# A change to a kernel

A Trainium2 kernel in raw Bass. Each change is traced through the code before it is run; then its result is given, and at the end why.

## The kernel

This version passes the check below. Parts that the changes do not touch are left out, as marked.

~~~python
from contextlib import ExitStack
import concourse.bass as bass
from concourse import mybir
ALU = mybir.AluOpType
ACT = mybir.ActivationFunctionType
F32 = mybir.dt.float32
BF16 = mybir.dt.bfloat16
I32 = mybir.dt.int32
U32 = mybir.dt.uint32
AX_X = mybir.AxisListType.X
P = 128
NEG = -1.0e30
LN_EPS = 1e-5
NORM_EPS = 1e-6
def build(nc, x, ctx_in, ik, ib, fk, fb, w_router, w_gate, w_up, w_down, consts, out):
    B, S, D = x.shape
    NH = ik.shape[1]
    HD = D // NH
    H1 = HD + 1
    CH = S // P
    NT = B * CH
    G = D // P
    HG = P // HD
    E = w_gate.shape[0]
    T = B * S
    C = -(-5 * T // (4 * E))
    SLOTS = E * C
    ROW = D + 4
# ... lines 29 to 36 stand in the diff
    out_rows = out.rearrange("b s d -> (b s) d")
    out_t = out.rearrange("b (c p) d -> p (b c) d", p=P)
    with ExitStack() as stack:
        def sb(name, shape, dt=F32):
            return stack.enter_context(nc.sbuf_tensor(name, shape, dt))
        def psum(name, shape, dt=F32):
# ... lines 43 to 45 left out
        W = sb("W", [P, NSLOT, 3, G, D])
        Wflat = W[:].rearrange("p s m g d -> p s (m g d)")
        rowsX = sb("rowsX", [P, NT, ROW])
        ctxN = sb("ctxN", [P, NT, D])
# ... lines 50 to 52 left out
        xn = sb("xn", [P, 2, D])
        st1 = sb("st1", [P, NT, 6])
        mv1 = sb("mv1", [P, NT, 2])
        ve = sb("ve", [P, 4, NH * H1 + CW - H1])
        vp = sb("vp", [P, 2, NH, H1])
        carried = sb("carried", [P, NH, H1])
        hs = sb("hs", [P, 4, NH, H1])
        sq = sb("sq", [P, 2, NH, HD])
        qm = sb("qm", [P, 2, G, HG, P])
        xt = sb("xt", [P, 2, D])
        xtT = sb("xtT", [P, 2, G, P])
        base = sb("base", [P, 2, D])
# ... lines 65 to 67 left out
        chdec = sb("chdec", [P, B * G, 2])
        small = sb("small", [P, 6, 2, NH])
        st2 = sb("st2", [P, 2, 6])
        bcoef = sb("bcoef", [P, 2, 2, 2])
        gsb = sb("gsb", [P, CH * 2 * B * NH])
        logits = sb("logits", [P, CH, E])
        lwork = sb("lwork", [P, 4, CH, E])
        hot = sb("hot", [P, B, CH, E], BF16)
        hotsum = sb("hotsum", [P, E], BF16)
        hotpart = sb("hotpart", [P, E], BF16)
        rsm = sb("rsm", [P, 8, CH])
        slot = sb("slot", [P, NT], U32)
        wg_in = sb("wg_in", [P, 3 * G, 2, NH])
        wg = sb("wg", [P, 2 * G, CW])
        wr = sb("wr", [P, G, CW])
        bias = sb("bias", [2 * B * NH, 1])
# ... lines 84 to 87 left out
        ident = cst[:, 0:P]
# ... lines 89 to 91 left out
        bgmask = cst[:, o:o + B * G]; o += B * G
        rev = cst[:, o:o + E]; o += E
        tri_f = cst[:, o:o + 2 * P]; o += 2 * P
        neghalf = cst[:, o:o + 2 * NH]; o += 2 * NH
        assert o == NC
        tri, ones = cstb[:, 0:P], cstb[:, P:2 * P]
        R = B * NH
# ... lines 99 to 111 left out
        ext = cut(2 * D).rearrange("p (e r) -> p e r", e=2)
        ebase = cut(4 * D).rearrange("p (e r) -> p e r", e=4)
        eout = cut(4 * D).rearrange("p (e r) -> p e r", e=4)
        extT = cut(2 * G * CW).rearrange("p (e g c) -> p e g c", e=2, g=G)
        esil = cut(2 * G * C).rearrange("p (e g c) -> p e g c", e=2, g=G)
        ehT = cut(2 * G * C).rearrange("p (e g c) -> p e g c", e=2, g=G)
        pq = psum("pq", [P, 4, 512])
        pown = psum("pown", [P, 512])
        pearly = psum("pearly", [P, 512])
        pstate = psum("pstate", [P, 512])
        pmisc = psum("pmisc", [P, 512])
# ... lines 123 to 130 stand in the diff
        cst_in, par_in, par_in2 = sem("cst_in"), sem("par_in"), sem("par_in2")
        w_in = [sem(f"w_in{s}") for s in range(NSLOT)]
        init_set, init_out = sem("init_set"), sem("init_out")
        cstb_set, ones_set = sem("cstb_set"), sem("ones_set")
        ln1_ready, xn_ready, tr1_ready, qk_copied = sem("ln1_ready"), sem("xn_ready"), sem("tr1_ready"), sem("qk_copied")
        rstd1_ready = sem("rstd1_ready")
# ... lines 137 to 141 left out
        m_ready, m_in = sem("m_ready"), [sem(f"m_in{b}") for b in range(B)]
        tokT_done, tok_ready, chsel_ready, chdec_done, chdec_ready = (
            sem("tokT_done"), sem("tok_ready"), sem("chsel_ready"), sem("chdec_done"), sem("chdec_ready"))
        mb_raw, mb_ready = sem("mb_raw"), sem("mb_ready")
        ve_ready, vp_ready = sem("ve_ready"), sem("vp_ready")
        scores_done, exp_done, c_ready = sem("scores_done"), sem("exp_done"), sem("c_ready")
        own_done, early_done, state_done, state_ready = (
            sem("own_done"), sem("early_done"), sem("state_done"), sem("state_ready"))
        fresh_ready, carried_ready, hs_ready = sem("fresh_ready"), sem("carried_ready"), sem("hs_ready")
        sq_ready, z_ready, r_ready = sem("sq_ready"), sem("z_ready"), sem("r_ready")
        norm_step, var_ready, rstd_ready, xt_ready = (
            sem("norm_step"), sem("var_ready"), sem("rstd_ready"), sem("xt_ready"))
        base_ready = sem("base_ready")
        base_out = [sem(f"base_out{i}") for i in range(2)]
        xtT_done, xtT_ready, log_done, log_ready = sem("xtT_done"), sem("xtT_ready"), sem("log_done"), sem("log_ready")
        route_step, lexp_in, lexp_ready, hot_ready, cnt_done, slot_ready = (
            sem("route_step"), sem("lexp_in"), sem("lexp_ready"), sem("hot_ready"), sem("cnt_done"), sem("slot_ready"))
        cnt_read = sem("cnt_read")
        rows_out = sem("rows_out")
# ... lines 161 to 164 left out
        idset, e_pad = sem("idset"), sem("e_pad")
        zeros_set, wg_ready = sem("zeros_set"), sem("wg_ready")
        qm_in = [sem(f"qm_in{i}") for i in range(2)]
        coef_ready = sem("coef_ready")
# ... lines 169 to 174 left out
        def _(sp):
            for b in range(B):
                sp.dma_start(rowsX[:, b * CH:(b + 1) * CH, 0:D], x_t[:, b * CH:(b + 1) * CH, :]).then_inc(x_in[b], 16)
# ... lines 178 to 180 left out
                if b == 0:
                    with nc.allow_non_contiguous_dma(reason="small parameters"):
                        for i, kern in enumerate((ik, fk)):
                            sp.dma_start(wg_in[:, :, i, :], kern.rearrange("(a p) h -> p a h", p=P)).then_inc(par_in, 16)
            with nc.allow_non_contiguous_dma(reason="small parameters"):
                sp.wait_ge(zeros_set, 1)
                sp.dma_start(wr[:, :, 0:E], w_router.rearrange("(g p) e -> p g e", p=P)).then_inc(par_in2, 16)
                for i, bb in enumerate((ib, fb)):
                    for r in range(B):
                        lo = (i * B + r) * NH
                        sp.dma_start(bias[lo:lo + NH, :], bb.rearrange("(h a) -> h a", a=1)).then_inc(par_in2, 16)
            sp.wait_ge(init_set, 2)
            k = SLOTS // P
            sp.dma_start(xbuf.rearrange("(p k) r -> p k r", k=k),
                         xinit[:].unsqueeze(1).broadcast_to([P, k, ROW])).then_inc(init_out, 16)
# ... lines 196 to 201 left out
            def store_base(n):
                sp.wait_ge(base_ready, n + 1)
                sp.dma_start(out_t[:, n, :], base[:, n % 2, :]).then_inc(base_out[n % 2], 16)
            def spread_queries(n):
# ... lines 206 to 210 left out
                for h in range(HG):
                    r = slice(h * HD, (h + 1) * HD)
# ... lines 213 to 216 left out
            for b in range(B):
# ... lines 218 to 229 left out
            def load_rows(q):
                sp.dma_start(erow[0:C, 4 * q % NR:4 * q % NR + 4, :],
                             xbuf[4 * q * C:4 * (q + 1) * C, :].rearrange("(e c) r -> c e r", c=C)
                             ).then_inc(erow_in[q % 4], 16)
            sp.wait_ge(rows_out, 16 * NT)
            for q in range(NR // 4):
                load_rows(q)
            for e in range(E):
                if e % 4 == 3 and e // 4 + NR // 4 < E // 4:
# ... lines 239 to 241 left out
                if e + NSLOT < E:
                    sp.wait_ge(e_y, e + 1)
                    load_expert(e + NSLOT)
            for i in range(4):
                sp.wait_ge(e_stored[i], 16 * (E // 4))
        @block.gpsimd
        def _(pool):
            nc.gpsimd.memset(xinit[:], 0.0).then_inc(init_set, 1)
            pool.wait_ge(init_set, 1)
            nc.gpsimd.iota(xinit[:, D + 3:D + 4].bitcast(I32), pattern=[[0, 1]], base=T,
                           channel_multiplier=0).then_inc(init_set, 1)
            nc.gpsimd.iota(rowsX[:, :, D + 3].bitcast(I32), pattern=[[P, NT]], base=0,
                           channel_multiplier=1).then_inc(idset, 1)
            nc.gpsimd.memset(wr[:], 0.0).then_inc(zeros_set, 1)
# ... lines 256 to 259 left out
            for b in range(B):
                pool.wait_ge(ln1_ready, b + 1)
                v = mv1[:, b * CH:(b + 1) * CH, 1]
                nc.gpsimd.tensor_tensor(v, v, neghalf[:, 0:CH], ALU.pow).then_inc(rstd1_ready, 1)
            def broadcast_m(n, s):
                b, c = divmod(n, CH)
                pool.wait_ge(m_in[b], 16)
                if n >= 4:
# ... lines 268 to 274 stand in the diff
                nc.gpsimd.partition_broadcast(v, m_seq[32 * b:32 * b + 1, :, c, :], channels=P).then_inc(mb_raw, 1)
                pool.wait_ge(mb_raw, n + 1)
                nc.gpsimd.affine_select(out=v, in_=v, compare_op=ALU.is_ge, fill=NEG, base=0,
                                        pattern=[[0, NH], [1, P]], channel_multiplier=-1).then_inc(mb_ready, 1)
            def values(n):
                b, c = divmod(n, CH)
# ... lines 281 to 284 left out
                nc.gpsimd.tensor_tensor(vp[:, n_state(n) % 2],
                                        ve[:, n % 4, 0:NH * H1].rearrange("p (h d) -> p h d", h=NH), w,
                                        ALU.mult).then_inc(vp_ready, 1)
            pool.wait_ge(ones_set, 2)
            pool.wait_ge(zeros_set, 2)
# ... lines 290 to 322 stand in the diff
                if e < E:
                    pool.wait_ge(e_xt, e + 1)
                    if e >= 4:
                        pool.wait_ge(e_out, e - 3)
                    nc.gpsimd.tensor_tensor(ebase[0:C, e % 4, :], erow[0:C, e % NR, 0:D], ext[0:C, e % 2, :],
                                            ALU.add).then_inc(e_base, 1)
                d = e - 2
                if d >= 0:
                    pool.wait_ge(e_out, d + 1)
                    nc.gpsimd.indirect_dma_start(
                        out=out_rows, out_offset=bass.IndirectOffsetOnAxis(
                            ap=erow[0:C, d % NR, D + 3:D + 4].bitcast(U32), axis=0),
                        in_=eout[0:C, d % 4, :], in_offset=None, bounds_check=T - 1,
                        oob_is_err=False).then_inc(e_stored[d % 4], 16)
        @block.scalar
        def _(act):
            for n in range(NT):
                act.wait_ge(tr1_ready, n + 1)
                nc.scalar.copy(qkT[:, :, chunk(n)],
                               pq[:, n % 4, :].rearrange("p (a t) -> p a t", t=P)).then_inc(qk_copied, 1)
# ... lines 343 to 345 left out
            nc.scalar.activation(logf[0:R, :], logf[0:R, :], ACT.Exp, scale=-1.0).then_inc(act_gate, 1)
            act.wait_ge(act_gate, 2)
            nc.scalar.activation(logf[0:R, :], logf[0:R, :], ACT.Ln, bias=1.0).then_inc(softplus_ready, 1)
            act.wait_ge(args_ready, 1)
            nc.scalar.activation(args[0:3 * R, :], args[0:3 * R, :], ACT.Exp).then_inc(exps_ready, 1)
            act.wait_ge(tokT_done, 1)
            nc.scalar.copy(tok[:], pstate[:].rearrange("p (c r) -> p c r", c=CH)).then_inc(tok_ready, 1)
            act.wait_ge(tok_ready, 1)
            def values(n):
# ... lines 355 to 359 left out
                nc.scalar.copy(ve[:, n % 4, 0:NH * H1].rearrange("p (h d) -> p h d", h=NH)[:, :, 0:HD],
                               ctxN[:, n, :].rearrange("p (h d) -> p h d", h=NH)).then_inc(ve_ready, 1)
            act.wait_ge(ones_set, 1)
            def decay_of(n):
                b, c = divmod(n, CH)
                act.wait_ge(mb_ready, n + 1)
                for h in range(NH):
                    v = decay[:, n % 4, h * P:(h + 1) * P]
# ... lines 368 to 410 stand in the diff
                    act.wait_ge(e_h, e - 1)
                nc.scalar.activation(esil[:, e % 2],
                                     pq[:, e % 2, 0:G * CW].rearrange("p (g c) -> p g c", g=G)[:, :, 0:C],
                                     ACT.Silu).then_inc(e_sil, 1)
        @block.tensor
        def _(pe):
            def gates(n):
                pe.wait_ge(qk_copied, n + 1)
                for i in range(2 * G):
                    last = nc.tensor.matmul(pown[:, n * 2 * NH:n * 2 * NH + CW], qkT[:, i, chunk(n)], wg[:, i, :],
                                            start=(i == 0), stop=(i == 2 * G - 1))
                last.then_inc(gates_done, 1)
            pe.wait_ge(cst_in, 16)
            for n in range(NT):
# ... lines 425 to 429 left out
                for i in range(2 * G):
                    src = xn[:, n % 2, i * P:(i + 1) * P] if i < G else ctxN[:, n, (i - G) * P:(i - G + 1) * P]
                    last = nc.tensor.transpose(pq[:, n % 4, i * P:(i + 1) * P], src, ident)
                last.then_inc(tr1_ready, 1)
# ... lines 434 to 439 left out
            for c in range(CH):
                last = nc.tensor.transpose(pearly[0:2 * R, chunk(c)], gsb[:, c * 2 * R:(c + 1) * 2 * R], ident)
            last.then_inc(gatesT_done, 1)
            pe.wait_ge(exps_ready, 1)
            pe.wait_ge(args_ready, 2)
            for c in range(CH):
                last = nc.tensor.transpose(pstate[:, chunk(c)], args[:, chunk(c)], ident)
            last.then_inc(tokT_done, 1)
            pe.wait_ge(chsel_ready, 1)
            nc.tensor.matmul(pmisc[:, 0:2 * B * G], headrow[R:2 * R, :], gsb[R:2 * R, 0:2 * B * G],
                             start=True, stop=True).then_inc(chdec_done, 1)
            def scores(n):
                pe.wait_ge(qm_in[n % 2], 16 * HG * (n // 2 + 1))
                if n >= 2:
                    pe.wait_ge(c_ready, n - 1)
                for g in range(G):
                    last = nc.tensor.matmul(pq[:, 2 * (n % 2) + g, :], kT[:, g, chunk(n)],
                                            qm[:, n % 2, g].rearrange("p h i -> p (h i)"), start=True, stop=True)
                last.then_inc(scores_done, 1)
            def outputs(n):
                c = n % CH
                if c > 0:
                    pe.wait_ge(state_ready, n_state(n - 1))
                    if n_state(n - 1) > 1:
                        pe.wait_ge(carried_ready, n_state(n - 1) - 1)
                    for g in range(G):
                        w = HG * H1
                        last = nc.tensor.matmul(early[:, g * w:(g + 1) * w], qT[:, g, chunk(n)],
                                                state[:, n_state(n - 1) % 2, g, :], start=True, stop=True)
                    last.then_inc(early_done, 1)
                pe.wait_ge(c_ready, n + 1)
                pe.wait_ge(ve_ready, n + 1)
                if n == 0:
                    pe.wait_ge(gates_copied, 1)
                else:
                    pe.wait_ge(hs_ready, n)
                for h in range(NH):
                    last = nc.tensor.matmul(pown[:, h * H1:h * H1 + CW], decay[:, n % 4, h * P:(h + 1) * P],
                                            ve[:, n % 4, h * H1:h * H1 + CW], start=True, stop=True)
                last.then_inc(own_done, 1)
            def state_sum(n):
# ... lines 481 to 484 left out
                else:
                    pe.wait_ge(tok_ready, 1)
                w = HG * H1
                for g in range(G):
                    last = nc.tensor.matmul(pstate[:, g * w:(g + 1) * w], ctxN[:, n, g * P:(g + 1) * P],
# ... lines 490 to 535 stand in the diff
                    pe.wait_ge(e_xtT, e - 1)
                bank = (pown, pearly)[e % 2]
                v = ext[0:C, e % 2, :].rearrange("c (p g) -> c g p", g=G)
                for g in range(G):
                    last = nc.tensor.transpose(bank[:, g * C:(g + 1) * C], v[:, g, :], ident[0:C, 0:C])
                last.then_inc(e_xtT_done, 1)
            def e_gate_up(e):
# ... lines 543 to 548 left out
                for m in range(2):
                    for j in range(G):
                        o_ = pq[:, e % 2, (m * G + j) * CW:(m * G + j + 1) * CW]
                        for g in range(G):
                            w = W[:, s, m, g, :].rearrange("p (m j) -> p j m", j=G)[:, j, :]
                            last = nc.tensor.matmul(o_, w, extT[:, e % 2, g, :], start=(g == 0), stop=(g == G - 1))
                last.then_inc(e_gu, 1)
            def e_down(e):
# ... lines 557 to 559 left out
                for j in range(G):
                    last = nc.tensor.matmul(pq[0:C, 2 + e % 2, 0:D], ehT[:, e % 2, j, :], W[:, e % NSLOT, 2, j, :],
                                            start=(j == 0), stop=(j == G - 1))
                last.then_inc(e_y, 1)
            e_transpose(0)
            for e in range(E):
                if e + 1 < E:
# ... lines 567 to 570 left out
            e_down(E - 1)
        @block.vector
        def _(dve):
            V = nc.vector
            V.memset(wg[:], 0.0).then_inc(wg_ready, 1)
            V.memset(hotsum[:], 0.0).then_inc(cstb_set, 1)
            def xn_of(b):
                dve.wait_ge(rstd1_ready, b + 1)
                for n in range(b * CH, (b + 1) * CH):
                    if n >= 2:
                        dve.wait_ge(tr1_ready, n - 1)
                    V.tensor_scalar(xn[:, n % 2, :], rowsX[:, n, 0:D], mv1[:, n, 0:1], mv1[:, n, 1:2],
                                    ALU.subtract, ALU.mult).then_inc(xn_ready, 1)
            for b in range(B):
                dve.wait_ge(x_in[b], 16)
                for n in range(b * CH, (b + 1) * CH):
                    V.bn_stats(st1[:, n, :], rowsX[:, n, 0:D]).then_inc(gate_step, 1)
# ... lines 588 to 605 left out
            xn_of(B - 1)
            gs = [B * (2 * CH + 1)]
# ... lines 608 to 612 left out
            for c in range(CH):
                last = V.tensor_copy(gsb[:, c * 2 * R:(c + 1) * 2 * R].rearrange("p (g b h) -> p g b h", g=2, b=B),
                                     pgate[:, c])
            last.then_inc(gates_copied, 1)
            dve.wait_ge(gatesT_done, 1)
            dve.wait_ge(par_in2, 16 * (1 + 2 * B))
            V.tensor_scalar(gates_sb[0:2 * R, :], pearly[0:2 * R, :], bias[:, 0:1], None,
# ... lines 620 to 641 left out
            sel = gsb[R:2 * R, 0:2 * B * G].rearrange("p (g k) -> p g k", k=2)
            V.tensor_tensor(sel, bgmask[R:2 * R, :].unsqueeze(2).broadcast_to([R, B * G, 2]),
                            A[R:2 * R, 1:3, P - 1:P].rearrange("p a b -> p b a").broadcast_to([R, B * G, 2]),
                            ALU.mult).then_inc(chsel_ready, 1)
            dve.wait_ge(chdec_done, 1)
            V.tensor_copy(chdec[:], pmisc[:, 0:2 * B * G].rearrange("p (g k) -> p g k", k=2)).then_inc(chdec_ready, 1)
            dve.wait_ge(tok_ready, 1)
            dve.wait_ge(chdec_ready, 1)
            def decay_scores(n):
                dve.wait_ge(scores_done, n + 1)
                dve.wait_ge(exp_done, n + 1)
                V.scalar_tensor_tensor(out=decay[:, n % 4, :],
                                       in0=pq[:, 2 * (n % 2):2 * (n % 2) + 2, :].rearrange("p g i -> p (g i)"),
                                       scalar=float(HD) ** -0.5, in1=decay[:, n % 4, :],
                                       op0=ALU.mult, op1=ALU.mult).then_inc(c_ready, 1)
            def combine(n):
                b, c = divmod(n, CH)
                if n >= 4:
                    dve.wait_ge(norm_step, n // 2 - 1)
                ow = own.rearrange("p (h d) -> p h d", h=NH)
                if c > 0:
                    w = tok[:, c, R + b * NH:R + (b + 1) * NH].unsqueeze(2).broadcast_to([P, NH, H1])
                    dve.wait_ge(early_done, n_state(n - 1))
                    V.tensor_tensor(carried[:], early.rearrange("p (h d) -> p h d", h=NH), w,
                                    ALU.mult).then_inc(carried_ready, 1)
                    dve.wait_ge(carried_ready, n_state(n - 1))
                    dve.wait_ge(own_done, n + 1)
                    V.tensor_tensor(hs[:, n % 4], ow, carried[:], ALU.add).then_inc(hs_ready, 1)
                else:
                    dve.wait_ge(own_done, n + 1)
                    V.tensor_copy(hs[:, n % 4], ow).then_inc(hs_ready, 1)
            def normalizer(q):
                b, c = divmod(2 * q, CH)
                dve.wait_ge(hs_ready, 2 * q + 2)
                total = hs[:, 2 * (q % 2):2 * (q % 2) + 2, :, HD]
                n0 = small[:, 0]
                link(V.scalar_tensor_tensor(out=n0, in0=total, scalar=-1.0, in1=total, op0=ALU.mult, op1=ALU.max))
                link(V.tensor_tensor(n0, n0, tok[:, c:c + 2, 2 * R + b * NH:2 * R + (b + 1) * NH], ALU.max))
                link(V.tensor_scalar(n0, n0, NORM_EPS, None, ALU.add))
                link(V.tensor_tensor(n0, n0, n0, ALU.mult))
                dve.wait_ge(sq_ready, q + 1)
                link(V.tensor_reduce(small[:, 1], sq[:], AX_X, ALU.add))
                if q >= 2:
                    dve.wait_ge(r_ready, q - 1)
                V.scalar_tensor_tensor(out=small[:, 2 + q % 2], in0=n0, scalar=1e-6, in1=small[:, 1],
                                       op0=ALU.mult, op1=ALU.add).then_inc(z_ready, 1)
# ... lines 688 to 692 left out
            def update_state(n):
# ... lines 694 to 708 left out
                for g in range(G):
                    last = V.scalar_tensor_tensor(out=state[:, k % 2, g, :], in0=state[:, (k - 1) % 2, g, :],
                                                  scalar=chdec[:, b * G + g, c - 1:c], in1=fresh[:, g * w:(g + 1) * w],
                                                  op0=ALU.mult, op1=ALU.add)
                last.then_inc(state_ready, 1)
            def residual(q):
                dve.wait_ge(r_ready, q + 1)
                r = small[:, 4 + q % 2].rearrange("p c h -> p (c h)").unsqueeze(2).broadcast_to([P, 2 * NH, HD])
                hv = hs[:, 2 * (q % 2):2 * (q % 2) + 2].rearrange("p c h d -> p (c h) d")[:, :, 0:HD]
                V.tensor_tensor(hv, hv, r, ALU.mult).then_inc(norm_step, 1)
                dve.wait_ge(norm_step, q + 1)
                xv = rowsX[:, 2 * q:2 * q + 2, 0:D]
                x3 = xv.rearrange("p c (h d) -> p c h d", h=NH)
                link(V.tensor_tensor(x3, x3, hs[:, 2 * (q % 2):2 * (q % 2) + 2, :, 0:HD], ALU.add))
                V.bn_stats(st2[:, 0, :], xv[:, 0])
                link(V.bn_stats(st2[:, 1, :], xv[:, 1]))
                V.bn_aggr(rowsX[:, 2 * q, D:D + 2], st2[:, 0, :])
                link(V.bn_aggr(rowsX[:, 2 * q + 1, D:D + 2], st2[:, 1, :]))
                v = rowsX[:, 2 * q:2 * q + 2, D + 1]
                V.tensor_scalar(v, v, LN_EPS, None, ALU.add).then_inc(var_ready, 1)
            def norm_x1(q):
                dve.wait_ge(rstd_ready, q + 1)
                if q >= 1:
                    dve.wait_ge(xtT_done, 2 * q)
                for n in (2 * q, 2 * q + 1):
                    V.tensor_scalar(xt[:, n % 2, :], rowsX[:, n, 0:D], rowsX[:, n, D:D + 1],
                                    rowsX[:, n, D + 1:D + 2], ALU.subtract, ALU.mult).then_inc(xt_ready, 1)
                if q >= 2:
                    dve.wait_ge(base_ready, 2 * q - 2)
                mean, rstd = (rowsX[:, 2 * q:2 * q + 2, D + i] for i in range(2))
                V.tensor_scalar(bcoef[:, q % 2, :, 0], rstd, 1.0, None, ALU.add)
                V.scalar_tensor_tensor(out=bcoef[:, q % 2, :, 1], in0=mean, scalar=-1.0, in1=rstd,
                                       op0=ALU.mult, op1=ALU.mult).then_inc(coef_ready, 1)
            def choose(b):
                dve.wait_ge(log_ready, (b + 1) * CH)
                mx, g3, fm = rsm[:, 0, :], rsm[:, 1, :], rsm[:, 2, :]
                def wide(v):
                    return v.unsqueeze(2).broadcast_to([P, CH, E])
                link(V.tensor_reduce(mx, logits[:], AX_X, ALU.max))
                V.tensor_tensor(lwork[:, 0], logits[:], wide(mx), ALU.subtract).then_inc(lexp_in, 1)
                dve.wait_ge(lexp_in, b + 1)
                link(V.scalar_tensor_tensor(out=lwork[:, 2], in0=lwork[:, 0], scalar=0.0,
                                            in1=rev.unsqueeze(1).broadcast_to([P, CH, E]), op0=ALU.is_ge, op1=ALU.mult))
                link(V.tensor_reduce(fm, lwork[:, 2], AX_X, ALU.max))
                link(V.tensor_tensor(hot[:, b], lwork[:, 2], wide(fm), ALU.is_equal))
                V.engine_nop().then_inc(hot_ready, 1)
                dve.wait_ge(lexp_ready, b + 1)
                link(V.tensor_reduce(g3, lwork[:, 1], AX_X, ALU.add))
                link(V.reciprocal(rowsX[:, b * CH:(b + 1) * CH, D + 2], g3))
            def place(b):
                fm, pos, over, sl = (rsm[:, i, :] for i in range(2, 6))
                dve.wait_ge(cnt_done, b + 1)
                V.tensor_tensor(lwork[:, 3], cnt_ps.rearrange("p (t e) -> p t e", t=CH), hot[:, b],
                                ALU.mult).then_inc(cnt_read, 1)
                dve.wait_ge(cnt_read, b + 1)
                link(V.tensor_reduce(pos, lwork[:, 3], AX_X, ALU.add))
                link(V.tensor_scalar(over, pos, float(C), float(2 * SLOTS), ALU.is_ge, ALU.mult))
                link(V.scalar_tensor_tensor(out=sl, in0=fm, scalar=-float(C), in1=pos, op0=ALU.mult, op1=ALU.add))
                link(V.tensor_tensor(sl, sl, over, ALU.add))
                V.tensor_scalar(slot[:, b * CH:(b + 1) * CH], sl, float(E * C), None, ALU.add).then_inc(slot_ready, 1)
                if b + 1 < B:
                    with nc.allow_low_precision(reason="counts up to 16 are exact in bfloat16"):
# ... lines 771 to 793 stand in the diff
                if e >= 2:
                    dve.wait_ge(e_xtT_done, e - 1)
                    dve.wait_ge(e_base, e - 1)
                r = erow[0:C, e % NR, :]
                V.tensor_scalar(ext[0:C, e % 2, :], r[:, 0:D], r[:, D:D + 1], r[:, D + 1:D + 2],
                                ALU.subtract, ALU.mult).then_inc(e_xt, 1)
# ... lines 800 to 805 left out
            def e_mul(e):
# ... lines 807 to 809 left out
                V.tensor_tensor(ehT[:, e % 2],
                                pq[:, e % 2, G * CW:2 * G * CW].rearrange("p (g c) -> p g c", g=G)[:, :, 0:C],
                                esil[:, e % 2], ALU.mult).then_inc(e_h, 1)
            def e_combine(e):
# ... lines 814 to 817 left out
                V.scalar_tensor_tensor(out=eout[0:C, e % 4, :], in0=pq[0:C, 2 + e % 2, 0:D],
                                       scalar=erow[0:C, e % NR, D + 2:D + 3], in1=ebase[0:C, e % 4, :],
                                       op0=ALU.mult, op1=ALU.add).then_inc(e_out, 1)
            dve.wait_ge(own_done, NT)
            V.memset(extT[:, :, :, C:CW], 0.0).then_inc(e_pad, 1)
# ... lines 823 to 825 left out
            for e in range(E):
                if e + 1 < E:
                    e_evac(e + 1)
                if e + 2 < E:
# ... lines 830 to 833 left out
            e_combine(E - 1)
_INS = ['x', 'ctx_1024', 'L0_xattn_igate_kernel', 'L0_xattn_igate_bias', 'L0_xattn_fgate_kernel',
        'L0_xattn_fgate_bias', 'L0_ffn_w_router', 'L0_ffn_w_gate', 'L0_ffn_w_up', 'L0_ffn_w_down']
def shape_constants(B, D, NH, E):
    import numpy as np
    HD = D // NH
    G, HG, H1 = D // P, P // HD, HD + 1
    R = B * NH
    p = np.arange(P)
    ident = np.eye(P)
    head = np.repeat(np.arange(HG), H1)
    blockmask = np.tile((p[:, None] // HD == head[None, :]) * HD ** -0.5, (1, G))
    r = p - R
    headrow = (r[:, None] % HG == p[None, :] // HD) * 1.0
    bgmask = (r[:, None] // HG == np.arange(B * G)[None, :]) * 1.0
    rev = np.tile(E - np.arange(E), (P, 1))
    before = (p[:, None] < p[None, :]) * 1.0
    return np.concatenate([ident, blockmask, headrow, bgmask, rev, before, np.ones((P, P)),
                           np.full((P, 2 * NH), -0.5)], axis=1).astype(np.float32)
def kernel(**inputs):
# ... lines 854 to 859 left out
    for name in _INS:
        a = _np.ascontiguousarray(inputs[name])
        arrays[f"in_{name}_dram"] = a
        args.append(nc.dram_tensor(f"in_{name}_dram", a.shape, _mybir.dt.from_np(a.dtype), kind="ExternalInput").ap())
# ... lines 864 to 866 left out
    args.append(nc.dram_tensor("in_consts_dram", c.shape, _mybir.dt.from_np(c.dtype), kind="ExternalInput").ap())
    args.append(nc.dram_tensor("out_0_dram", (b, s, d), _mybir.dt.float32, kind="ExternalOutput").ap())
# ... lines 869 to 871 left out
~~~

## The check

Each version is built for the chip and then run in the instruction-level simulator with its race detector on. The run must end, and the outputs must be finite and agree with the reference within bounds. A version can fail by a data race, a semaphore race, a deadlock, NaN or inf, wrong values, a read of memory that it has not written, or a refusal by the build. The simulator fills memory that was never written with NaN and refuses most reads of bytes that still belong to an earlier tile. The race detector takes semaphore waits and drains, with what follows from them, as order. Queue order serves between TensorE's matmuls and transposes, except in the row-tile case below; on another engine it does not order a compute instruction's write after an earlier compute instruction's read, whatever the distance. It also counts as data races, when nothing orders them, two engines on one PSUM bank and 32-partition quadrant, reads included; two matmuls from different row tiles of one tiling mode into one bank and quadrant; and two Pool instructions in which different Q7 cores both read or both write the same 16 partitions, the cores being counted from each operand's start partition. A wait on an engine's compute instruction covers its earlier compute instructions. Most reads of SBUF or PSUM bytes last written under another tensor's name are refused, padding included.

## Change 1, to the kernel above

~~~diff
--- before.py
+++ after.py
@@ -29,8 +29,7 @@
     CW = 96
     NSLOT = 11
     LAG = 5
-    ROUTED = LAG + 1
-    STEPS = NT + ROUTED + 1
+    CHOSEN = LAG + CH
     xbuf = nc.dram_tensor("xbuf", [SLOTS, ROW], F32).ap()
     x_t = x.rearrange("b (c p) d -> p (b c) d", p=P)
     ctx_t = ctx_in.rearrange("b (c p) d -> p (b c) d", p=P)
@@ -123,8 +122,10 @@
         pgate = pown[:, 0:NT * 2 * NH].rearrange("p (b c g h) -> p c g b h", b=B, c=CH, g=2)
         own = pown[:, 0:NH * H1]
         early = pearly[:, 0:NH * H1]
-        xtT_ps = pmisc[:, 0:G * P]
-        log_ps = pmisc[:, 256:256 + CW]
+        def xtT_ps(n):
+            return (pmisc if n <= NT - LAG else pq[:, n % 4])[:, 0:G * P]
+        def log_ps(n):
+            return (pmisc if n <= NT - LAG else pq[:, n % 4])[:, G * P:G * P + CW]
         cnt_ps = pmisc[:, 256 + CW:256 + CW + CH * E]
         x_in = [sem(f"x_in{b}") for b in range(B)]
         c_in = [sem(f"c_in{b}") for b in range(B)]
@@ -268,7 +269,7 @@
                     pool.wait_ge(own_done, n - 3)
                 for signal, count in ((mb_ready, n), (vp_ready, n_state(s) if s >= 0 and n > 1 else 0),
                                       (r_ready, (s - 1) // 2), (rstd_ready, (s - 2) // 2),
-                                      (rows_out, 16 * CH * ((s - 1 - ROUTED) // CH))):
+                                      (rows_out, 16 * CH * ((s - 3 - LAG) // CH))):
                     if count > 0:
                         pool.wait_ge(signal, count)
                 v = decay[:, n % 4, :].rearrange("p (h i) -> p h i", i=P)
@@ -290,33 +291,40 @@
             broadcast_m(0, 0)
             broadcast_m(1, 0)
             pool.wait_ge(tok_ready, 1)
-            for s in range(STEPS):
-                if s < NT and s % CH < CH - 1:
+            def scatter_rows(b):
+                pool.wait_ge(slot_ready, b + 1)
+                if b == 0:
+                    pool.wait_ge(init_out, 16)
+                    pool.wait_ge(idset, 1)
+                for n in range(b * CH, (b + 1) * CH):
+                    nc.gpsimd.indirect_dma_start(
+                        out=xbuf, out_offset=bass.IndirectOffsetOnAxis(ap=slot[:, n:n + 1], axis=0),
+                        in_=rowsX[:, n, :], in_offset=None, bounds_check=SLOTS - 1,
+                        oob_is_err=False).then_inc(rows_out, 16)
+            def head_scale(q):
+                pool.wait_ge(z_ready, q + 1)
+                nc.gpsimd.tensor_tensor(small[:, 4 + q % 2].rearrange("p c h -> p (c h)"),
+                                        small[:, 2 + q % 2].rearrange("p c h -> p (c h)"), neghalf,
+                                        ALU.pow).then_inc(r_ready, 1)
+            def row_scale(q):
+                pool.wait_ge(var_ready, q + 1)
+                v = rowsX[:, 2 * q:2 * q + 2, D + 1]
+                nc.gpsimd.tensor_tensor(v, v, neghalf[:, 0:2], ALU.pow).then_inc(rstd_ready, 1)
+            for s in range(NT):
+                if s % CH < CH - 1:
                     values(s)
                 if s + 2 < NT:
                     broadcast_m(s + 2, s)
-                if s >= ROUTED + CH and (s - ROUTED) % CH == 0 and (s - ROUTED) // CH <= B:
-                    b = (s - ROUTED) // CH - 1
-                    pool.wait_ge(slot_ready, b + 1)
-                    if b == 0:
-                        pool.wait_ge(init_out, 16)
-                        pool.wait_ge(idset, 1)
-                    for n in range(b * CH, (b + 1) * CH):
-                        nc.gpsimd.indirect_dma_start(
-                            out=xbuf, out_offset=bass.IndirectOffsetOnAxis(ap=slot[:, n:n + 1], axis=0),
-                            in_=rowsX[:, n, :], in_offset=None, bounds_check=SLOTS - 1,
-                            oob_is_err=False).then_inc(rows_out, 16)
-                if s % 2 == 0 and 2 <= s <= NT:
-                    q = (s - 2) // 2
-                    pool.wait_ge(z_ready, q + 1)
-                    nc.gpsimd.tensor_tensor(small[:, 4 + q % 2].rearrange("p c h -> p (c h)"),
-                                            small[:, 2 + q % 2].rearrange("p c h -> p (c h)"), neghalf,
-                                            ALU.pow).then_inc(r_ready, 1)
-                if s % 2 == 1 and 3 <= s <= NT + 1:
-                    q = (s - 3) // 2
-                    pool.wait_ge(var_ready, q + 1)
-                    v = rowsX[:, 2 * q:2 * q + 2, D + 1]
-                    nc.gpsimd.tensor_tensor(v, v, neghalf[:, 0:2], ALU.pow).then_inc(rstd_ready, 1)
+                if s >= CHOSEN + 2 and (s - CHOSEN - 2) % CH == 0:
+                    scatter_rows((s - CHOSEN - 2) // CH)
+                if s % 2 == 0 and s >= 2:
+                    head_scale((s - 2) // 2)
+                if s % 2 == 1 and s >= 3:
+                    row_scale((s - 3) // 2)
+            head_scale(NT // 2 - 1)
+            row_scale(NT // 2 - 1)
+            scatter_rows(B - 2)
+            scatter_rows(B - 1)
             for i in range(2):
                 pool.wait_ge(base_out[i], 16 * NT // 2)
             for e in range(E + 2):
@@ -368,43 +376,68 @@
                     last = nc.scalar.activation(v, v, ACT.Exp,
                                                 bias=tok[:, c, 3 * R + b * NH + h:3 * R + b * NH + h + 1])
                 last.then_inc(exp_done, 1)
+            def squares(q):
+                act.wait_ge(hs_ready, 2 * q + 2)
+                if q >= 1:
+                    act.wait_ge(z_ready, q)
+                nc.scalar.activation(sq[:], hs[:, 2 * (q % 2):2 * (q % 2) + 2, :, 0:HD], ACT.Square,
+                                     scale=float(HD) ** -0.5).then_inc(sq_ready, 1)
+            def copy_x1(n):
+                act.wait_ge(xtT_done, n + 1)
+                if n >= 2:
+                    act.wait_ge(log_done, n - 1)
+                nc.scalar.copy(xtT[:, n % 2], xtT_ps(n).rearrange("p (g t) -> p g t", g=G)).then_inc(xtT_ready, 1)
+            def base_rows(n):
+                act.wait_ge(coef_ready, n // 2 + 1)
+                if n >= 2:
+                    act.wait_ge(base_out[n % 2], 16 * (n // 2))
+                nc.scalar.activation(base[:, n % 2, :], rowsX[:, n, 0:D], ACT.Identity,
+                                     bias=bcoef[:, n // 2 % 2, n % 2, 1:2],
+                                     scale=bcoef[:, n // 2 % 2, n % 2, 0:1]).then_inc(base_ready, 1)
+            def copy_logits(n):
+                act.wait_ge(log_done, n + 1)
+                if n >= CH and n % CH == 0:
+                    act.wait_ge(hot_ready, n // CH)
+                nc.scalar.copy(logits[:, n % CH, :], log_ps(n)[:, 0:E]).then_inc(log_ready, 1)
+            def exp_logits(b):
+                act.wait_ge(lexp_in, b + 1)
+                nc.scalar.activation(lwork[:, 1], lwork[:, 0], ACT.Exp).then_inc(lexp_ready, 1)
             values(0)
             values(1)
             decay_of(0)
-            for s in range(STEPS):
+            for s in range(NT):
                 if s + 1 < NT:
                     decay_of(s + 1)
                 if s + 2 < NT:
                     values(s + 2)
-                n = s - LAG
-                if 0 <= n < NT:
-                    act.wait_ge(log_done, n + 1)
-                    if n >= CH and n % CH == 0:
-                        act.wait_ge(hot_ready, n // CH)
-                    nc.scalar.copy(logits[:, n % CH, :], log_ps[:, 0:E]).then_inc(log_ready, 1)
-                if s % 2 == 0 and 2 <= s <= NT:
-                    q = (s - 2) // 2
-                    act.wait_ge(hs_ready, 2 * q + 2)
-                    if q >= 1:
-                        act.wait_ge(z_ready, q)
-                    nc.scalar.activation(sq[:], hs[:, 2 * (q % 2):2 * (q % 2) + 2, :, 0:HD], ACT.Square,
-                                         scale=float(HD) ** -0.5).then_inc(sq_ready, 1)
-                n = s - 4
-                if 0 <= n < NT:
-                    act.wait_ge(xtT_done, n + 1)
-                    if n >= 2:
-                        act.wait_ge(log_done, n - 1)
-                    nc.scalar.copy(xtT[:, n % 2], xtT_ps.rearrange("p (g t) -> p g t", g=G)).then_inc(xtT_ready, 1)
-                    act.wait_ge(coef_ready, n // 2 + 1)
-                    if n >= 2:
-                        act.wait_ge(base_out[n % 2], 16 * (n // 2))
-                    nc.scalar.activation(base[:, n % 2, :], rowsX[:, n, 0:D], ACT.Identity,
-                                         bias=bcoef[:, n // 2 % 2, n % 2, 1:2],
-                                         scale=bcoef[:, n // 2 % 2, n % 2, 0:1]).then_inc(base_ready, 1)
-                if s >= LAG and (s - LAG) % CH == CH - 1 and (s - LAG) // CH < B:
-                    b = (s - LAG) // CH
-                    act.wait_ge(lexp_in, b + 1)
-                    nc.scalar.activation(lwork[:, 1], lwork[:, 0], ACT.Exp).then_inc(lexp_ready, 1)
+                if s >= LAG:
+                    copy_x1(s - LAG)
+                    base_rows(s - LAG)
+                if s >= CHOSEN and (s - CHOSEN) % CH == 0:
+                    exp_logits((s - CHOSEN) // CH)
+                if s % 2 == 0 and s >= 2:
+                    squares((s - 2) // 2)
+                if s >= LAG:
+                    copy_logits(s - LAG)
+            n = NT - LAG
+            copy_x1(n)
+            squares(NT // 2 - 1)
+            base_rows(n)
+            copy_logits(n)
+            copy_x1(n + 1)
+            copy_x1(n + 2)
+            exp_logits(B - 2)
+            copy_logits(n + 1)
+            copy_logits(n + 2)
+            base_rows(n + 1)
+            base_rows(n + 2)
+            copy_x1(n + 3)
+            copy_x1(n + 4)
+            copy_logits(n + 3)
+            copy_logits(n + 4)
+            exp_logits(B - 1)
+            base_rows(n + 3)
+            base_rows(n + 4)
             for e in range(E):
                 act.wait_ge(e_gu, e + 1)
                 if e >= 2:
@@ -490,46 +523,65 @@
                                             vp[:, k % 2, g * HG:(g + 1) * HG, :].rearrange("p h d -> p (h d)"),
                                             start=True, stop=True)
                 last.then_inc(state_done, 1)
-            for s in range(STEPS):
-                if s < NT:
-                    scores(s)
-                n = s - LAG
-                if 0 <= n < NT:
-                    pe.wait_ge(xtT_ready, n + 1)
-                    if n == 0:
-                        pe.wait_ge(par_in2, 16 * (1 + 2 * B))
-                    for g in range(G):
-                        last = nc.tensor.matmul(log_ps, xtT[:, n % 2, g, :], wr[:, g, :], start=(g == 0),
-                                                stop=(g == G - 1))
-                    last.then_inc(log_done, 1)
-                if s >= ROUTED + CH - 1 and (s - ROUTED) % CH == CH - 1 and (s - ROUTED) // CH < B:
-                    b = (s - ROUTED) // CH
-                    pe.wait_ge(hot_ready, b + 1)
-                    pe.wait_ge(log_ready, min(NT, s - LAG + 1))
-                    for t in range(CH):
-                        o_ = cnt_ps[:, t * E:(t + 1) * E]
-                        nc.tensor.matmul(o_, ones, hotsum[:], start=True, stop=False)
-                        for u in range(t):
-                            nc.tensor.matmul(o_, ones, hot[:, b, u, :], start=False, stop=False)
-                        last = nc.tensor.matmul(o_, tri, hot[:, b, t, :], start=False, stop=True)
-                    last.then_inc(cnt_done, 1)
-                n = s - 1
-                if 0 <= n < NT:
-                    outputs(n)
-                if s < NT and s % CH < CH - 1:
+            def router(n):
+                pe.wait_ge(xtT_ready, n + 1)
+                if n == 0:
+                    pe.wait_ge(par_in2, 16 * (1 + 2 * B))
+                for g in range(G):
+                    last = nc.tensor.matmul(log_ps(n), xtT[:, n % 2, g, :], wr[:, g, :], start=(g == 0),
+                                            stop=(g == G - 1))
+                last.then_inc(log_done, 1)
+            def counts(b):
+                pe.wait_ge(hot_ready, b + 1)
+                for t in range(CH):
+                    o_ = cnt_ps[:, t * E:(t + 1) * E]
+                    nc.tensor.matmul(o_, ones, hotsum[:], start=True, stop=False)
+                    for u in range(t):
+                        nc.tensor.matmul(o_, ones, hot[:, b, u, :], start=False, stop=False)
+                    last = nc.tensor.matmul(o_, tri, hot[:, b, t, :], start=False, stop=True)
+                last.then_inc(cnt_done, 1)
+            def transpose_x1(n):
+                pe.wait_ge(xt_ready, n + 1)
+                if n == 0:
+                    pe.wait_ge(chdec_ready, 1)
+                for g in range(G):
+                    last = nc.tensor.transpose(xtT_ps(n)[:, g * P:(g + 1) * P], xt[:, n % 2, g * P:(g + 1) * P], ident)
+                last.then_inc(xtT_done, 1)
+            for s in range(NT):
+                scores(s)
+                if s >= LAG:
+                    if s > LAG:
+                        pe.wait_ge(log_ready, s - LAG)
+                    if s > CHOSEN:
+                        pe.wait_ge(cnt_read, (s - CHOSEN - 1) // CH + 1)
+                    transpose_x1(s - LAG)
+                if s >= 1:
+                    outputs(s - 1)
+                if s % CH < CH - 1:
                     state_sum(s)
-                n = s - 4
-                if 0 <= n < NT:
-                    pe.wait_ge(xt_ready, n + 1)
-                    if n >= 1:
-                        pe.wait_ge(log_ready, n)
-                    else:
-                        pe.wait_ge(chdec_ready, 1)
-                    if s >= ROUTED + CH - 1:
-                        pe.wait_ge(cnt_read, (s - ROUTED + 1) // CH)
-                    for g in range(G):
-                        last = nc.tensor.transpose(xtT_ps[:, g * P:(g + 1) * P], xt[:, n % 2, g * P:(g + 1) * P], ident)
-                    last.then_inc(xtT_done, 1)
+                if s >= CHOSEN and (s - CHOSEN) % CH == 0:
+                    pe.wait_ge(xtT_ready, s - LAG + 1)
+                    counts((s - CHOSEN) // CH)
+                if s >= LAG:
+                    router(s - LAG)
+            n = NT - LAG
+            pe.wait_ge(log_ready, n)
+            transpose_x1(n)
+            outputs(NT - 1)
+            router(n)
+            pe.wait_ge(c_ready, NT)
+            transpose_x1(n + 1)
+            transpose_x1(n + 2)
+            pe.wait_ge(log_ready, n + 1)
+            counts(B - 2)
+            router(n + 1)
+            router(n + 2)
+            transpose_x1(n + 3)
+            transpose_x1(n + 4)
+            router(n + 3)
+            router(n + 4)
+            pe.wait_ge(cnt_read, B - 1)
+            counts(B - 1)
             def e_transpose(e):
                 pe.wait_ge(e_xt, e + 1)
                 if e >= 2:
@@ -771,23 +823,32 @@
                         link(V.tensor_reduce(hotpart[:], hot[:, b].rearrange("p t e -> p e t"), AX_X, ALU.add))
                     link(V.tensor_tensor(hotsum[:], hotsum[:], hotpart[:], ALU.add))
             dve.wait_ge(cstb_set, 2)
-            for s in range(STEPS):
-                if s < NT:
-                    decay_scores(s)
-                if s < NT and s % CH < CH - 1:
+            for s in range(NT):
+                if s > CHOSEN and (s - CHOSEN - 1) % CH == 0:
+                    dve.wait_ge(log_ready, s - LAG)
+                    place((s - CHOSEN - 1) // CH)
+                decay_scores(s)
+                if s >= CHOSEN and (s - CHOSEN) % CH == 0:
+                    choose((s - CHOSEN) // CH)
+                if s % CH < CH - 1:
                     update_state(s)
-                if 0 <= s - 1 < NT:
+                if s >= 1:
                     combine(s - 1)
-                if s % 2 == 0 and 4 <= s <= NT + 2:
+                if s % 2 == 0 and s >= 2:
+                    normalizer((s - 2) // 2)
+                if s % 2 == 0 and s >= 4:
                     norm_x1((s - 4) // 2)
-                if s % 2 == 0 and 2 <= s <= NT:
-                    normalizer((s - 2) // 2)
-                if s % 2 == 1 and 3 <= s <= NT + 1:
+                if s % 2 == 1 and s >= 3:
                     residual((s - 3) // 2)
-                if s >= ROUTED + CH - 1 and (s - ROUTED) % CH == CH - 1 and (s - ROUTED) // CH < B:
-                    place((s - ROUTED) // CH)
-                if s >= LAG + CH - 1 and (s - LAG) % CH == CH - 1 and (s - LAG) // CH < B:
-                    choose((s - LAG) // CH)
+            combine(NT - 1)
+            normalizer(NT // 2 - 1)
+            norm_x1(NT // 2 - 2)
+            choose(B - 2)
+            place(B - 2)
+            residual(NT // 2 - 1)
+            norm_x1(NT // 2 - 1)
+            choose(B - 1)
+            place(B - 1)
             def e_norm(e):
                 if e % 4 == 0:
                     dve.wait_ge(erow_in[e // 4 % 4], 16 * (e // NR + 1))
~~~

### Trace

1. Hunks in order:
   - Constants: `ROUTED`/`STEPS` go, `CHOSEN = LAG + CH` comes.
   - `xtT_ps(n)`, `log_ps(n)`: `pmisc` for n <= NT-LAG, else bank `pq[:, n % 4]`.
   - `broadcast_m`: the `rows_out` count becomes `(s - 3 - LAG) // CH`.
   - Pool: `scatter_rows`, `head_scale`, `row_scale`, with a tail.
   - ACT: `squares`, `copy_x1`, `base_rows`, `copy_logits`, `exp_logits`, reordered, with a tail.
   - PE: `router`, `counts`, `transpose_x1`, reordered, with a tail. This touches `pmisc`, `pq`, `log_ready`, `cnt_read`, `xtT_ready`, `c_ready`.
   - DVE: `place`, `choose`, `normalizer`, `norm_x1`, `residual` reordered, with a tail.

2. Sizes. `qm` into a 512-wide bank gives HG=4. HD=32, D=256, G=2 and NH=8 fit `pmisc[:, 256:...]`. `tok`, with 4R columns in a 128-wide chunk, fits R=32, B=4, CH=4, NT=16. E=32 fits `cnt_ps` at 352:480. So CHOSEN=9 and NT-LAG=11. Transposed x1 for n=12..15 goes to pq banks 0,1,2,3, using columns 0:256 and 256:352 of 512, one bank each.

3. Does `pmisc` stay exclusive around counts? Take s=9. `transpose_x1(4)` waits `log_ready` 4, so `copy_logits(3)` is done. `counts(0)` waits `xtT_ready` 5, so `copy_x1(4)` has left the bank. Then `router(4)` writes, and `copy_logits(4)` reads after `log_done` 5. DVE's `place(0)` at s=10 waits `log_ready` 5 and then `cnt_done` 1, so neither ACT nor PE is in the bank. PE's next write there, `transpose_x1(5)`, waits `cnt_read` (10-10)//4+1 = 1. ACT's next read waits `xtT_done` 6, after that. At s=13/14 the same holds with `xtT_ready` 9, `log_ready` 9 and `cnt_read` 2. The semaphores keep three engines apart in that bank.

4. Ordinary trips, n=s-5: `transpose_x1(n)` waits `log_ready` n, and `router(n)` waits `xtT_ready` n+1. For n=0, `chdec_ready` 1 covers DVE's earlier pmisc read. No pair is left open.

5. PE tail in pmisc. `transpose_x1(11)` follows `log_ready` 11; the loop already took `cnt_read` 2. `router(11)` waits `xtT_ready` 12. `counts(2)` waits `log_ready` 12, which covers `copy_x1(11)` and `copy_logits(11)`. `place(2)` reads while ACT works only on pq. `counts(3)` follows `pe.wait_ge(cnt_read, B - 1)` = 3, which closes the write against DVE's read.

6. PE tail in pq. Could `transpose_x1(12)` hit score banks still being read? `scores(14)` used banks 0,1 and `scores(15)` banks 2,3; `decay_scores` reads both. `pe.wait_ge(c_ready, NT)` = 16 covers all of them. `router(12)` in bank 0 waits `xtT_ready` 13, `router(13)` in bank 1 waits 14, and 14/15 likewise. Experts overwrite pq banks 0 and 2 later; the waits of `e_gate_up` are partly left out. Rows load only after `rows_out` 256, however, hence after `slot_ready` 4, `place(3)`, `choose(3)` and `log_ready` 16. `e_xt` depends on those rows, and expert 0's transposed input comes through it, so all logits reads are done.

7. Accumulation bits. The Trainium skill says a first matmul clears bits, not data, over the bank and quadrants. Each router group and each count group is issued whole before the next start. A transpose between groups therefore harms no open partial sum.

8. Loop progress, DVE s=9. `choose(0)` needs `log_ready` 4 (ACT s=8) and later `lexp_ready` 1. ACT reaches `exp_logits(0)` after `copy_x1(4)`, needing `xtT_done` 5. PE issues that before `outputs(8)`, with `xt_ready` 5 from `norm_x1(2)` at DVE s=8. `hot_ready` is raised before DVE waits `lexp_ready`, so `counts(0)` proceeds and no circle forms. At s=10 `place(0)` needs only PE s=9 and ACT s=9.

9. Even trips. `norm_x1(q)` at s=2q+4 needs `xtT_done` 2q: transpose 2q-1 is at PE s=2q+4, before `outputs(s-1)`, with `xt_ready` from two steps earlier. `base_ready` 2q-2 is `base_rows(2q-3)` at ACT s=2q+2. `normalizer((s-2)//2)` needs `squares`, which follows `base_rows(s-5)`; its `coef_ready` came at DVE s-2. Consistent.

10. Pool. At s, `r_ready` (s-1)//2 and `rstd_ready` (s-2)//2 equal what pool issued before s: s=12 gives 5 and 5, and head scales 0..4 and row scales 0..4 are out. `rows_out` at s=12 and 13 is 64*((s-8)//4) = 64. `scatter_rows(0)` was issued at s=11 and the next at s=15, so 64 is a full and unambiguous count. No broadcast follows s=13. `scatter_rows(1)` at s=15 waits `slot_ready` 2 from DVE s=14.

11. Tail progress, all engines:
   - PE `transpose_x1(11)`, `outputs(15)` → DVE `combine(15)`.
   - ACT `copy_x1(11)`, `squares(7)` → DVE `normalizer(7)` → pool `head_scale(7)`.
   - `norm_x1(6)` needs `rstd_ready` 7, `xtT_done` 12, `base_ready` 10: all present. PE transposes 12 and 13.
   - ACT `copy_logits(11)` gives `log_ready` 12; `copy_x1(12)`, `copy_x1(13)` need `log_done` 11 and 12: present. Then `exp_logits(2)` meets `choose(2)`.
   - `counts(2)` gets `hot_ready` 3 → `place(2)`, then `residual(7)` needs `r_ready` 8, which is out.
   - `norm_x1(7)` needs `rstd_ready` 8, `xtT_done` 14 and `base_ready` 12 (`base_rows(11)`, before `copy_logits(11)`).
   - Transposes 14, 15, routers, `copy_logits(15)`, `choose(3)`, `exp_logits(3)`, `counts(3)`, `place(3)`. It ends.

12. Reused SBUF. `copy_logits(12)` overwrites `logits` after `hot_ready` 3; both logits reads precede that signal. `xtT` slot n%2 waits `log_done` n-1. `xt` slots wait `xtT_done` 2q. `bcoef[q%2]` waits `base_ready` 2q-2. `small[:, 4+q%2]` is rewritten after `z_ready` q+1, which follows `residual(q-2)` on DVE. `fm` in `rsm` survives, since `place(b)` always precedes `choose(b+1)`. `hotsum` for `counts(b+1)` is updated in `place(b)`, ahead of `hot_ready` b+2.

13. Scattered data. `scatter_rows(2)` reads rows 8..11 while `residual(7)` writes 14, 15: disjoint. `scatter_rows(3)` waits `slot_ready` 4, after `rstd_ready` 8 and the `reciprocal` into D+2. Every row column is written, the ids by `idset`.

14. SP's step loop is left out. ACT's `base_rows(n)` moved from step n+4 to n+5, so a store issued ahead of the query spread for step n+5 would stall. The printed lines show no such order; nothing is assumed. `STEPS` in an unseen line cannot be judged either.

15. Forecast: printed waits close every bank and slot, and the tail drains in order. The riskiest new access is `transpose_x1(12)` into pq, closed by `pe.wait_ge(c_ready, NT)`. The remaining doubt is SP's unseen order. A pass is expected.

Verdict before the run: it passes the check (chance of passing: 84 in 100).

### Result

The version passed the check.

## Why change 1 passed

A near version failed with a data race:

~~~text
PsumBankConflict: PSUM bank conflict (core 0): PE WRITE(pmisc) and the earlier Activation READ(pmisc) both use PSUM bank 7, partitions 0-31, and nothing orders them: the earlier instruction is Activation instruction #138 and engine PE is only synchronized with Activation instructions through #128.
Prior Instruction I-1081 : ACT TensorCopy wait:S[log_done]>=3 out=[dt.float32@xtT_set:[[512, 128], [1, 256]]] in=[dt.float32@pmisc_set:[[512, 128], [1, 256]]]  update:S[xtT_ready]++1
[cut]
~~~

From that version to this one:

~~~diff
--- before.py
+++ after.py
@@ -561,4 +561,5 @@
                     state_sum(s)
                 if s >= CHOSEN and (s - CHOSEN) % CH == 0:
+                    pe.wait_ge(xtT_ready, s - LAG + 1)
                     counts((s - CHOSEN) // CH)
                 if s >= LAG:
@@ -825,4 +826,5 @@
             for s in range(NT):
                 if s > CHOSEN and (s - CHOSEN - 1) % CH == 0:
+                    dve.wait_ge(log_ready, s - LAG)
                     place((s - CHOSEN - 1) // CH)
                 decay_scores(s)
~~~

The change moves `counts` in front of `router`, so `router`'s own `xtT_ready` wait no longer comes before the count matmuls. It also drops the old wait for `log_ready`, `min(NT, s - LAG + 1)`, which covered that copy too. At s=9, PE issues `transpose_x1(4)`, then `outputs(8)` and `state_sum(9)`, then `counts(0)`. ACT's `copy_x1(4)` may still be reading columns 0:256 of `pmisc`, while the counts go to columns 352:480 of that bank. Disjoint columns do not help, because the stated check and the PSUM page of the Trainium skill both go by bank and 32-partition quadrant.

This version waits `pe.wait_ge(xtT_ready, s - LAG + 1)`, which is 5 and therefore covers `copy_x1(4)`. The near version lacked that line. Its message names an ACT read of `pmisc` into `xtT` after `log_done` >= 3, which is `copy_x1(4)`. The PE instruction itself is cut; it is likely the first matmul of `counts(0)`.

The second differing line guards the other pair. `router(4)` and `copy_logits(4)` follow `counts(0)` in the same bank, and `place(0)` on DVE reads it. `dve.wait_ge(log_ready, s - LAG)`, also 5, puts both before that read. A version lacking only this line was not run.

In the tail, `pe.wait_ge(log_ready, n + 1)`, which is 12, keeps `counts(2)` behind ACT's reads of `pmisc`, and `pe.wait_ge(cnt_read, B - 1)`, which is 3, keeps `counts(3)` behind the read in `place(2)`.

On a chip. No chip run of this version is shown, and a pass in the simulator leaves that open.

The trace in hindsight. The forecast was right. Step 3 decided it: it found both added waits with the right values, `xtT_ready` 5 and `log_ready` 5, and the PE return through `cnt_read` 1. Step 5 closed the tail.

Step 6 is false where it says "Experts overwrite pq banks 0 and 2 later". `pq[:, e % 2, ...]` and `pq[0:C, 2 + e % 2, 0:D]` use all four banks, 0 and 2 only for even e. Its chain through `rows_out` 256 still covers them all.

Step 2 inferred the shapes, since the input sizes are not printed. Step 6 leaned on partly left-out waits of `e_gate_up`. Step 14 left SP's order and any unseen use of `STEPS` open; the pass settles both for this build and simulator run.

To carry over. When work on a shared PSUM bank is moved ahead of an instruction whose wait also protected it, check that each engine's earlier access to that bank and quadrant is still waited for, even when the columns are disjoint.
